# A change to a kernel

A Trainium2 kernel in raw Bass. Each change is traced through the code before it is run; then its result is given, and at the end why.

## The inputs

The reference program's inputs, by name, type and shape:

~~~text
x: float32 [16, 64, 512]
ctx_4096: float32 [16, 64, 512]
fside_Bx32xSxS2_0: float32 [16, 32, 64, 64]
mask_1x1xSxS2_ff0: float32 [1, 1, 64, 64]
mask_BxSxS2_bk0: bool [16, 64, 64]
L0_xattn_q_proj_w: float32 [4096, 512]
L0_xattn_k_proj_w: float32 [1024, 512]
L0_xattn_v_proj_w: float32 [1024, 512]
L0_xattn_o_proj_w: float32 [512, 4096]
L0_xattn_q_norm_w: float32 [128]
L0_xattn_k_norm_w: float32 [128]
L0_ffn_weight: float32 [512, 512]
L0_ffn_bias: float32 [512]
L0_ffn_gate_w: float32 [8, 512]
L0_ffn_in_channel_scale: float32 [8, 512]
L0_ffn_out_channel_scale: float32 [8, 512]
L1_xattn_Wq: float32 [512, 512]
L1_xattn_bq: float32 [512]
L1_xattn_Wk: float32 [512, 512]
L1_xattn_bk: float32 [512]
L1_ffn_W_base: float32 [512, 512]
L1_ffn_b_base: float32 [512]
L1_ffn_enc0: float32 [32, 512]
L1_ffn_enc1: float32 [8, 512]
L1_ffn_coefs0: float32 [3, 512, 32]
L1_ffn_coefs1: float32 [3, 512, 8]
L1_ffn_mask0: bool [3, 512, 32]
L1_ffn_mask1: bool [3, 512, 8]
L2_xattn_Wq: float32 [512, 4096]
L2_xattn_Wk: float32 [512, 4096]
L2_xattn_Wv: float32 [512, 4096]
L2_xattn_Wo: float32 [4096, 512]
L2_ffn_W_base: float32 [512, 512]
L2_ffn_b_base: float32 [512]
L2_ffn_W_gate: float32 [8, 512]
L2_ffn_W_thr: float32 [512]
L2_ffn_b_thr: float32 [1]
L2_ffn_A_w: float32 [8, 16, 512]
L2_ffn_B_w: float32 [8, 512, 16]
L3_xattn_Wq: float32 [512, 4096]
L3_xattn_Wk: float32 [512, 512]
L3_xattn_Wv: float32 [512, 512]
L3_xattn_Wo: float32 [4096, 512]
L3_ffn_W_base: float32 [512, 512]
L3_ffn_b_base: float32 [512]
L3_ffn_W_router: float32 [8, 512]
L3_ffn_A: float32 [8, 16, 512]
L3_ffn_B: float32 [8, 512, 16]
~~~

## The kernel

This version passes the check below. Parts that the changes do not touch are left out, as marked.

~~~python
import math
from contextlib import ExitStack
import concourse.bass as bass
from concourse import mybir
FP32 = mybir.dt.float32
FP16 = mybir.dt.float16
BF16 = mybir.dt.bfloat16
U8 = mybir.dt.uint8
U32 = mybir.dt.uint32
ALU = mybir.AluOpType
ACT = mybir.ActivationFunctionType
AX = mybir.AxisListType
RMAX = bass.bass_isa.ReduceOp.max
P = 128
B, S, D = 16, 64, 512
TOK = B * S
TILES = TOK // P
KC = D // P
HG = 4
GROUPS = 8
UNITS = GROUPS * TILES
SCALE = 1.0 / math.sqrt(P)
EPS = 1e-5
LARGE = 1.0e30
FLOOR = 1.0e25
C_W = 2048.0
C_X = 31.0
C_N = 64.0
E8, R16 = 8, 16
R40 = 40
def at(t, per, plus):
    if isinstance(t, int):
        return per * t + plus
    r, d = t
    return r * (2 * per) + (per * d + plus)
class Signal:
    def __init__(self, sem, base=0):
        self.sem, self.base = sem, base
    def by(self, value):
        if isinstance(value, int):
            value = max(value, 0)
        return self.sem, value + self.base
class Chain:
    def __init__(self, signal):
        self.own, self.sem, self.count, self.base, self.per = signal, signal.sem, 0, 0, 0
    def next(self, t=0):
        self.count += 1
        return self.own.by(at(t, self.per, self.base + self.count) if self.per else self.base + self.count)
    def start_periods(self, first, per):
        self.base, self.per, self.count = self.base + self.count - first * per, per, 0
    def next_period(self, check=True):
        assert not check or self.count == self.per, (self.count, self.per)
        self.count = 0
    def end_periods(self, t):
        self.base, self.per = self.base + self.per * t, 0
def mm3(pe, out, lhs, rhs, first=True, last=True):
    pe.matmul(out, lhs[0], rhs[0], start=first, stop=False)
    pe.matmul(out, lhs[0], rhs[1], start=False, stop=False)
    return pe.matmul(out, lhs[1], rhs[0], start=False, stop=last)
def parity(t):
    return (t if isinstance(t, int) else t[1]) % 2
class Attention:
    CHAIN = {"dve": {0: 0, 2: 16, 3: 8}, "pool": {0: 23, 2: 17, 3: 12}}
# ... lines 64 to 70 stand in the diff
        self.per_slot = {6: [2, 2, 1, 1], 12: [3] * 4, 4: [1] * 4}[self.NT]
        self.pre = ["q", "k", "v"] if layer != 3 else ["k", "v", "q"]
        self.kinds = ["o", "q", "k", "v"] if layer != 3 else ["o", "q"]
        self.NP, self.NK = len(self.pre), len(self.kinds)
        names = ["raw0", "raw1", "w_ss", "w_tot", "w_scale", "w_hi", "w_lo", "misc", "misc_read",
                 "proj", "proj_hi", "proj_lo", "scores", "biased", "top", "exped", "rinv", "probs",
                 "turned", "turned_hi", "turned_lo", "mixed", "mixed_hi", "mixed_lo", "outp", "xadd",
                 "stat", "rstd", "xn", "xt", "xt_hi", "xt_lo", "dve", "pool"]
        names += {0: ["k_tot", "k_rs", "k_n", "k_nhi", "k_nlo", "q_tot", "q_rs"],
                  2: ["bias0", "bias1", "bias_sum", "masks"],
                  3: ["kv", "kv_hi", "kv_lo", "ctx_in", "ctx_hi", "ctx_lo", "kv_scale"]}[layer]
        self.misc_per = self.NK + (6 if layer == 0 else 0)
        slabs = self.NP + 7 * self.NK + 1
        totals = dict.fromkeys(("w_ss", "w_tot", "w_scale", "w_hi", "w_lo"), slabs)
        totals |= {"raw0": 16 * ((slabs + 1) // 2), "raw1": 16 * (slabs // 2), "stat": 1, "rstd": 1}
        totals |= dict.fromkeys(("misc", "misc_read"), self.NP + 7 * self.misc_per + 1 + (6 if layer == 0 else 0))
        totals |= dict.fromkeys(("proj", "proj_hi", "proj_lo"), 16 * self.NT)
        totals |= dict.fromkeys(("xn", "xt", "xt_hi", "xt_lo"), TILES)
        totals |= dict.fromkeys(("scores", "top", "exped", "rinv", "probs", "turned", "turned_hi", "turned_lo",
                                 "mixed", "mixed_hi", "mixed_lo", "outp", "xadd"), UNITS)
        totals |= {"biased": 0 if layer == 3 else UNITS}
        self.s = k.signals(f"a{layer}", names, totals)
    def events(self, t):
        ok = lambda b: t is None or 0 <= 8 * t + b < UNITS
        kinds = {7: 1, 8: 0}.get(t, self.NK)
        out, tile, misc = [], 0, 0
        for slot in range(8):
# ... lines 98 to 142 stand in the diff
                out.append(("tile", todo.pop(0), slot // 4))
        return out
    def periods(self, eng, emit, chain=None, per=0):
        emit(0, self.events(0))
        if chain:
            chain.start_periods(1, per)
        with eng.Fori(0, 3) as r:
            for d in (1, 2):
                emit((r, d), self.events(None))
                if chain:
                    chain.next_period()
        emit(7, self.events(7))
        if chain:
            chain.next_period(False)
        emit(8, self.events(8))
        if chain:
            chain.end_periods(8)
    def group(self, t, b):
        return (parity(t) + b // 8) % 2
    def slab(self, kind, par, part):
        k = self.k
        if kind == "o":
            return k.wo[:, par, part]
        if kind == "q" or self.layer == 2:
            return k.wproj[:, "qkv".index(kind), par, part]
        if self.layer == 0:
            return k.wsmall[:, "qkv".index(kind) - 1, par, part]
        return k.wproj[:, 0, 1, part] if kind == "k" else k.wo[:, 1, part]
    def raw(self, j, kind):
        if self.layer == 0 and kind in "kv":
            return self.k.raw[:, j % 2, 0:512].rearrange("p (c n) -> p c n", c=KC)
        return self.k.raw[:, j % 2, :].rearrange("p (c n) -> p c n", c=KC)
    def xt(self, part, c, lo, n):
        return self.k.xt[:, part, c, lo:lo + n]
    def sp(self, sp):
        k, s = self.k, self.s
        raws = (s["raw0"], s["raw1"])
        def load(kind, g, j, free):
            sp.wait_ge(*s["w_lo"].by(free))
            src = self.dram[kind]
            if kind in "kv" and self.layer == 3:
                src = src[0]
            elif isinstance(g, int):
                src = src[g]
            else:
                src = src[bass.ds(g, 1)].rearrange("o p n -> (o p) n")
            dst = k.raw[:, j % 2, 0:src.shape[-1]]
            sp.dma_start(dst, src).then_inc(raws[j % 2].sem, 16)
        if self.layer == 2:
            sp.dma_start(k.mask_u8[:, :, :], self.dram["mask"]).then_inc(s["masks"].sem, 16)
        for j, kind in enumerate(self.pre):
            load(kind, 0, j, j - 1)
        if self.layer == 3:
            sp.wait_ge(*self.before.by(self.before_count))
            sp.dma_start(k.ctx_in[:, :, :], self.dram["ctx_t"]).then_inc(s["ctx_in"].sem, 16)
        def bias(t, b):
            if isinstance(t, int):
                n = 8 * t + b
                src = self.dram["bias"][n]
                free = n - 1
# ... lines 203 to 208 left out
        def emit(t, events):
            kinds = {7: 1, 8: 0}.get(t, self.NK) if isinstance(t, int) else self.NK
            for slot in range(8):
                if self.layer == 2 and (not isinstance(t, int) or 0 <= 8 * t + slot - 4 < UNITS):
                    bias(t, slot - 4)
                if slot % 2 == 0 and slot // 2 < kinds:
                    n, kind = slot // 2, self.kinds[slot // 2]
# ... lines 216 to 219 left out
    def act(self, act):
# ... lines 221 to 224 left out
        def squares(kind, j, par, raw_count, free=None):
# ... lines 226 to 261 left out
        def emit(t, events):
            for e in events:
                if e[0] == "w_squares":
                    n, kind = e[1], self.kinds[e[1]]
# ... lines 266 to 270 left out
                    else:
                        par, free = 1 - parity(t), (s["proj"], at(t, 2 * self.NT, 0))
# ... lines 273 to 277 left out
                elif e[0] == "w_convert":
                    n, kind = e[1], self.kinds[e[1]]
                    par = parity(t) if kind == "o" else 1 - parity(t)
                    convert(kind, self.NP + n + self.NK * parity(t), par, at(t, self.NK, self.NP + n + 1))
                elif e[0] == "tile":
                    _, m, part = e
                    name = self.tiles[m - self.NT * part]
                    count = at(t, 2 * self.NT, m + 1)
# ... lines 286 to 290 left out
                    if self.layer == 0 and name == "K0":
# ... lines 292 to 296 left out
                        ins.then_inc(s["proj_hi"].sem, 1)
                        continue
                    if self.layer == 0 and name[0] == "Q":
                        if name == "Q0":
# ... lines 301 to 305 left out
                    act.activation(self.dest(name, part, 0), self.shaped(src), ACT.Copy).then_inc(s["proj_hi"].sem, 1)
                elif e[0] == "k_turn":
                    _, misc, part = e
                    act.wait_ge(*s["misc"].by(at(t, self.misc_per, self.NP + misc + 1)))
                    act.activation(k.dest("K0", part, 0), bank[7][:, :], ACT.Copy,
                                   scale=k.wqk[:, 0:1]).then_inc(s["k_nhi"].sem, 1)
                elif e[0] == "q_sum":
                    _, misc, part = e
                    act.wait_ge(*s["misc"].by(at(t, self.misc_per, self.NP + misc + 1)))
                    act.activation(k.qrow[:, :], bank[7][:, :], ACT.Copy).then_inc(s["misc_read"].sem, 1)
                elif e[0] == "scores":
                    b = e[1]
                    act.wait_ge(*s["top"].by(at(t, 8, b + 1)))
                    act.wait_ge(*s["turned"].by(at(t, 8, b - 1)))
                    for h in range(HG):
# ... lines 321 to 349 left out
    def mix_src(self):
        if self.layer == 3:
            return self.k.bank[5][:, :].rearrange("p (b h n) -> p b h n", b=2, h=HG)
        return self.k.bank[5][:, :]
    def mix_dst(self, b, part):
        a = self.k.A[:, b % 2, part, :]
        if self.layer == 3:
            return a.rearrange("p (h b n) -> p b h n", b=2, h=HG)
        return a
    def pe(self, pe):
        k, s, bank = self.k, self.s, self.k.bank
        pe.wait_ge(*self.before.by(self.before_count))
        def w_sum(j, ss_count, free):
            pe.wait_ge(*s["misc_read"].by(free))
            pe.wait_ge(*s["w_ss"].by(ss_count))
            pe.matmul(bank[7][:, 0:1], k.ones[:, :], k.w_ss[:, j % 2:j % 2 + 1],
                      start=True, stop=True).then_inc(s["misc"].sem, 1)
        for j in range(self.NP):
            w_sum(j, j + 1, j)
# ... lines 369 to 377 left out
            pe.wait_ge(*s["ctx_lo"].by(4))
            for m in range(32):
                pe.wait_ge(*s["kv_lo"].by(m - 1))
                for c in range(KC):
                    if m < 16:
                        kvh, q4 = m // 4, m % 4
                        lhs = [self.slab("k", 0, i)[:, c, kvh * P:(kvh + 1) * P] for i in range(2)]
                        rhs = [k.hid[:, i, c, q4 * 4:q4 * 4 + 4, :] for i in range(2)]
                    else:
                        b = m - 16
                        lhs = [k.hid[:, i, c, b, :] for i in range(2)]
                        rhs = [self.slab("v", 0, i)[:, c, :] for i in range(2)]
                    ins = mm3(pe, bank[m % 2][:, :], lhs, rhs, c == 0, c == KC - 1)
                ins.then_inc(s["kv"].sem, 1)
            pe.wait_ge(*s["kv_lo"].by(32))
        def emit(t, events):
            par = parity(t)
            for e in events:
                if e[0] == "w_sum":
                    _, n, misc = e
                    w_sum(self.NP + n + self.NK * par, at(t, self.NK, self.NP + n + 1),
                          at(t, self.misc_per, self.NP + misc))
                elif e[0] == "tile":
                    _, m, part = e
                    name = self.tiles[m - self.NT * part]
                    if m == 0:
                        pe.wait_ge(*s["w_lo"].by(at(t, self.NK, self.NP - (self.layer != 3))))
                    if name == "V0":
                        pe.wait_ge(*s["w_lo"].by(at(t, self.NK, self.NP)))
                    pe.wait_ge(*s["proj_lo"].by(at(t, 2 * self.NT, m - 1)))
                    h = int(name[1])
                    if name[0] in "KV" and self.layer == 0:
                        for tt in range(4):
                            for c in range(KC):
                                lhs = [k.ct[:, i, c, (part * 4 + tt) * P:(part * 4 + tt + 1) * P] for i in range(2)]
                                rhs = [self.slab(name[0].lower(), par, i)[:, c, :] for i in range(2)]
                                ins = mm3(pe, bank[m % 2][:, tt * P:(tt + 1) * P], lhs, rhs, c == 0, c == KC - 1)
                        ins.then_inc(s["proj"].sem, 1)
                        continue
                    for c in range(KC):
                        if name[0] == "V":
                            lhs = [k.ct[:, i, c, (part * 4 + h) * P:(part * 4 + h + 1) * P] for i in range(2)]
                            rhs = [self.slab("v", par, i)[:, c, :] for i in range(2)]
                        else:
                            kind = name[0].lower()
                            lhs = [self.slab(kind, par, i)[:, c, h * P:(h + 1) * P] for i in range(2)]
                            if self.layer == 3:
                                rhs = [k.hid[:, i, c, part * 8:part * 8 + 8, S:2 * S] for i in range(2)]
                            else:
                                src = k.xt if kind == "q" else k.ct
                                rhs = [src[:, i, c, part * 512:(part + 1) * 512] for i in range(2)]
                        ins = mm3(pe, bank[m % 2][:, :], lhs, rhs, c == 0, c == KC - 1)
                    ins.then_inc(s["proj"].sem, 1)
                elif e[0] == "k_turn":
                    _, misc, part = e
                    pe.wait_ge(*s["misc_read"].by(at(t, self.misc_per, self.NP + misc)))
                    pe.wait_ge(*s["k_n"].by(at(t, 2, part + 1)))
                    for tt in range(4):
                        ins = pe.transpose(bank[7][:, tt * P:(tt + 1) * P], k.kraw[:, tt * P:(tt + 1) * P], k.ident[:, :])
                    ins.then_inc(s["misc"].sem, 1)
# ... lines 438 to 444 stand in the diff
                                            start=h + i == 0, stop=h + i == HG)
                    ins.then_inc(s["misc"].sem, 1)
                elif e[0] == "q_turn":
                    _, misc, part = e
                    pe.wait_ge(*s["misc_read"].by(at(t, self.misc_per, self.NP + misc)))
                    for tt in range(4):
                        ins = pe.transpose(bank[7][:, tt * P:(tt + 1) * P], k.qrow[:, tt * P:(tt + 1) * P],
                                           k.ident[:, :])
                    ins.then_inc(s["misc"].sem, 1)
                elif e[0] == "scores":
                    b = e[1]
                    hf, pt = (b // 4) % 2, b % 4
                    pe.wait_ge(*(s["exped"] if self.layer == 3 else s["biased"]).by(at(t, 8, b - 1)))
                    out = bank[2 + b % 2]
                    if b % 4 == 0:
                        need = {0: 5, 2: 8, 3: 4}[self.layer]
                        pe.wait_ge(*s["proj_lo"].by(at(t, 2 * self.NT, self.NT * (b // 4) + need)))
                        if self.layer == 0:
                            pe.wait_ge(*s["k_nlo"].by(at(t, 2, b // 4 + 1)))
                    for j in range(4):
                        if self.layer == 3:
                            b2, hp = j // 2, j % 2
                            lhs = [k.q3[:, i, hf, hp, pt * 2 + b2].rearrange("p h n -> p (h n)") for i in range(2)]
                            rhs = [self.keys3(t, b, i, b2) for i in range(2)]
                        else:
                            kh = 0 if self.layer == 0 else j
                            lhs = [k.Q[:, i, hf, j, pt * P:(pt + 1) * P] for i in range(2)]
                            rhs = [k.K[:, i, hf, kh, pt * P:(pt + 1) * P] for i in range(2)]
                        ins = mm3(pe, out[:, j * P:(j + 1) * P], lhs, rhs)
                    ins.then_inc(s["scores"].sem, 1)
                elif e[0] == "turn":
                    b = e[1]
                    pe.wait_ge(*s["turned_lo"].by(at(t, 8, b)))
                    pe.wait_ge(*s["probs"].by(at(t, 8, b + 1)))
                    for j in range(4):
                        ins = pe.transpose(bank[4][:, j * P:(j + 1) * P], k.E[:, b % 2, j * P:(j + 1) * P], k.ident[:, :])
                    ins.then_inc(s["turned"].sem, 1)
                elif e[0] == "mix":
                    b = e[1]
                    hf, pt = (b // 4) % 2, b % 4
                    pe.wait_ge(*s["mixed_lo"].by(at(t, 8, b)))
                    pe.wait_ge(*s["turned_lo"].by(at(t, 8, b + 1)))
                    if b % 4 == 0 and self.layer != 3:
                        pe.wait_ge(*s["proj_lo"].by(at(t, 2 * self.NT, self.NT * (b // 4) + self.NT)))
                    out = bank[5]
                    pt_ = k.PT[:, b % 2]
                    if self.layer == 0:
                        lhs = [k.V[:, i, hf, 0, pt * P:(pt + 1) * P] for i in range(2)]
                        ins = mm3(pe, out[:, :], lhs, [pt_[:, i, :] for i in range(2)])
                    elif self.layer == 2:
                        for h in range(4):
                            cols = slice(h * P, (h + 1) * P)
                            ins = mm3(pe, out[:, cols], [k.V[:, i, hf, pt, cols] for i in range(2)],
                                      [pt_[:, i, cols] for i in range(2)])
                    else:
                        for b2 in range(2):
                            cols = slice(b2 * 256, (b2 + 1) * 256)
                            ins = mm3(pe, out[:, cols], [self.values3(t, b, i, b2) for i in range(2)],
                                      [pt_[:, i, cols] for i in range(2)])
                    ins.then_inc(s["mixed"].sem, 1)
                elif e[0] == "out":
                    b = e[1]
                    g = self.group(t, b)
                    pe.wait_ge(*s["xadd"].by(at(t, 8, b)))
# ... lines 509 to 530 left out
    def dve(self, dve):
# ... lines 532 to 534 left out
        def total(count):
            dve.wait_ge(*s["misc"].by(count))
        def w_total(j, count):
            dve.wait_ge(*s["misc"].by(count))
# ... lines 539 to 550 left out
            dve.wait_ge(*s["masks"].by(16))
            dve.tensor_scalar(k.mask2[:, :, :], k.mask_u8[:, :, :], -1.0, LARGE, ALU.add, ALU.mult)\
               .then_inc(s["masks"].sem, 1)
        if self.layer == 3:
            dve.wait_ge(*s["kv_scale"].by(1))
            for h in range(4):
                dve.wait_ge(*s["ctx_hi"].by(h + 1))
                dve.scalar_tensor_tensor(out=k.hid_ctx(1, h), in0=k.ctx_in_view(h),
                                         scalar=k.joint[:, 0:1], in1=k.hid_ctx(0, h),
                                         op0=ALU.mult, op1=ALU.subtract).then_inc(s["ctx_lo"].sem, 1)
        dve.wait_ge(*s["rstd"].by(1))
        def norm(t):
            dve.wait_ge(*s["xt"].by(t - 1))
            dve.tensor_scalar(k.Sm[:, t % 2, :], k.x[:, t, :], k.mv[:, t, 0:1], k.rstd[:, t:t + 1],
                              ALU.subtract, ALU.mult).then_inc(s["xn"].sem, 1)
        norm(0)
        for t in range(TILES):
            if t + 1 < TILES:
                norm(t + 1)
            dve.wait_ge(*s["xt_hi"].by(t + 1))
            if self.layer == 3:
                dve.tensor_tensor(k.hid_lat(1, t),
                                  bank[t % 2][:, :].rearrange("p (c b n) -> p c b n", c=KC, b=2),
                                  k.hid_lat(0, t), ALU.subtract).then_inc(s["xt_lo"].sem, 1)
            else:
                dve.tensor_tensor(k.xt[:, 1, :, t * P:(t + 1) * P],
                                  bank[t % 2][:, :].rearrange("p (c n) -> p c n", c=KC),
                                  k.xt[:, 0, :, t * P:(t + 1) * P], ALU.subtract).then_inc(s["xt_lo"].sem, 1)
        if self.layer == 2:
            dve.wait_ge(*s["xt"].by(TILES))
            dve.memset(k.Sm[:, :, :], -LARGE).then_inc(ch.sem, 1)
            dve.wait_ge(*ch.next())
        if self.layer == 3:
            for m in range(32):
                dve.wait_ge(*s["kv_hi"].by(m + 1))
                dve.tensor_tensor(k.kv3(m, 1), bank[m % 2][:, :], k.kv3(m, 0), ALU.subtract).then_inc(s["kv_lo"].sem, 1)
        def emit(t, events):
            par = parity(t)
            for e in events:
                if e[0] == "w_sum":
                    _, n, misc = e
                    w_total(self.NP + n + self.NK * par, at(t, self.misc_per, self.NP + misc + 1))
                elif e[0] == "w_convert":
                    n, kind = e[1], self.kinds[e[1]]
                    low(kind, self.NP + n + self.NK * par, par if kind == "o" else 1 - par,
                        at(t, self.NK, self.NP + n + 1))
                elif e[0] == "tile":
                    _, m, part = e
                    name = self.tiles[m - self.NT * part]
                    dve.wait_ge(*s["proj_hi"].by(at(t, 2 * self.NT, m + 1)))
                    if self.layer == 0 and name == "K0":
                        dve.wait_ge(*s["k_nlo"].by(at(t, 2, part)))
                        dve.tensor_copy(k.kraw[:, :], bank[m % 2][:, :]).then_inc(s["proj_lo"].sem, 1)
                    else:
                        ins = dve.tensor_tensor(self.dest(name, part, 1), self.shaped(bank[m % 2][:, :]),
                                                self.dest(name, part, 0), ALU.subtract)
                        if self.layer == 0 and name[0] == "Q":
                            h = int(name[1])
                            ins = dve.tensor_tensor(k.q_parts[:, 1, h, :], k.qsq[:, h, :], k.q_parts[:, 0, h, :],
                                                    ALU.subtract)
# ... lines 611 to 624 stand in the diff
                    _, misc, part = e
                    dve.wait_ge(*s["k_nhi"].by(at(t, 2, part + 1)))
                    dve.scalar_tensor_tensor(out=k.dest("K0", part, 1), in0=bank[7][:, :], scalar=k.wqk[:, 0:1],
                                             in1=k.dest("K0", part, 0), op0=ALU.mult,
                                             op1=ALU.subtract).then_inc(s["k_nlo"].sem, 1)
                    dve.wait_ge(*s["k_nlo"].by(at(t, 2, part + 1)))
                    dve.tensor_copy(k.peak[:, 5:6], k.peak[:, 4:5]).then_inc(s["misc_read"].sem, 1)
                elif e[0] == "q_turn":
                    _, misc, part = e
                    dve.wait_ge(*s["misc"].by(at(t, self.misc_per, self.NP + misc + 1)))
                    dve.wait_ge(*s["q_rs"].by(at(t, 2, part)))
                    dve.tensor_scalar(k.qtot[:, :].rearrange("p (t h) -> p t h", t=4),
                                      bank[7][:, :].rearrange("p (t n) -> p t n", t=4)[:, :, 0:HG], 1.0 / P, k.eps_q[:, par:par + 1],
                                      ALU.mult, ALU.add).then_inc(s["q_tot"].sem, 1)
                    dve.wait_ge(*s["q_tot"].by(at(t, 2, part + 1)))
                    dve.tensor_copy(k.qtot2[:, :], k.qtot[:, :]).then_inc(s["misc_read"].sem, 1)
                elif e[0] == "scores":
                    b = e[1]
                    i2, g = b % 2, self.group(t, b)
                    pair = b % 8
                    dve.wait_ge(*s["scores"].by(at(t, 8, b + 1)))
                    src = bank[2 + i2]
                    if self.layer == 3:
                        dve.wait_ge(*s["exped"].by(at(t, 8, b - 1)))
                        dve.tensor_reduce(k.nmax[:, i2, :], src[:, :].rearrange("p (h n) -> p h n", h=HG),
                                          AX.X, ALU.max, negate=True).then_inc(ch.sem, 1)
                        dve.wait_ge(*ch.next(t))
                        dve.tensor_scalar(k.nmax2[:, i2, :], k.nmax[:, i2, :], k.qk[:, g:g + 1], None, ALU.mult)\
                           .then_inc(s["top"].sem, 1)
                        continue
                    dve.wait_ge(*s["exped"].by(at(t, 8, b - 1)))
                    if self.layer == 0:
                        if b % 4 == 0:
                            dve.wait_ge(*s["q_rs"].by(at(t, 2, b // 4 + 1)))
                        hf = (b // 4) % 2
                        for h in range(HG):
                            cols = slice(h * P, (h + 1) * P)
                            i = (b % 4) * HG + h
                            ins = dve.scalar_tensor_tensor(out=k.Sm[:, i2, cols], in0=src[:, cols],
                                                           scalar=k.rq[:, hf, i:i + 1], in1=k.mask0[:, :],
                                                           op0=ALU.mult, op1=ALU.add)
                        ins.then_inc(s["biased"].sem, 1)
                    else:
                        dve.wait_ge(*s["bias_sum"].by(at(t, 8, b + 1)))
                        blk = lambda v, q, n: v[q * S:(q + 1) * S, :].rearrange("p (h n) -> p h n", h=HG)[:, :, n]
                        for q in range(2):
                            own = slice(q * S, (q + 1) * S)
                            ins = dve.scalar_tensor_tensor(
                                out=blk(k.Sm[:, i2, :], q, own), in0=blk(src, q, own),
                                scalar=k.qk[own, g:g + 1], in1=blk(k.bias_in[:, i2, :], q, slice(0, S)),
                                op0=ALU.mult, op1=ALU.add)
                        ins.then_inc(s["biased"].sem, 1)
                    dve.wait_ge(*s["biased"].by(at(t, 8, b + 1)))
                    ins = dve.tensor_reduce(k.nmax[:, i2, :], k.Sm[:, i2, :].rearrange("p (h n) -> p h n", h=HG),
                                            AX.X, ALU.max, negate=True)
                    if self.layer == 2:
                        ins.then_inc(ch.sem, 1)
                        dve.wait_ge(*ch.next(t))
                        ins = dve.tensor_scalar(k.nmax[:, i2, :], k.nmax[:, i2, :], FLOOR, None, ALU.min)
                    ins.then_inc(s["top"].sem, 1)
# ... lines 685 to 703 left out
                elif e[0] == "out":
# ... lines 705 to 707 left out
                    dve.scalar_tensor_tensor(out=k.x[:, pair, :], in0=bank[6][:, :], scalar=k.osc[:, g:g + 1],
                                             in1=k.x[:, pair, :], op0=ALU.mult, op1=ALU.add).then_inc(s["xadd"].sem, 1)
        self.periods(dve, emit, ch, self.CHAIN["dve"][self.layer])
    def pool(self, pool):
# ... lines 712 to 714 left out
        def tt(out, a, b, op, t=0, sem=None):
            ins = pool.tensor_tensor(out, a, b, op)
            if sem is None:
                ins.then_inc(ch.sem, 1)
                pool.wait_ge(*ch.next(t))
            else:
                ins.then_inc(sem.sem, 1)
        def scales(kind, j, par, count, t=0):
            pool.wait_ge(*s["misc_read"].by(count))
            i = slice(j % 2, j % 2 + 1)
            tot, sc = k.w_tot[:, i], k.w_scale[:, i]
            kp = slice(par, par + 1)
            inv = k.inv["qkvo".index(kind)][:, kp]
            tt(sc, tot, k.c_mhalf, ALU.pow, t)
            tt(inv, tot, k.c_half, ALU.pow, t)
            tt(inv, inv, k.c_icw, ALU.mult, t)
            last = lambda: tt(sc, sc, k.c_cw, ALU.mult, t, s["w_scale"])
            if self.layer == 0 and kind in "qk":
                tt(k.tmp, sc, k.c_cw, ALU.mult, t)
                if kind == "k":
                    tt(k.tmp, k.tmp, k.s_c[:, 0:1], ALU.mult, t)
                tt(k.tmp, k.tmp, k.tmp, ALU.mult, t)
                tt((k.eps_q if kind == "q" else k.eps_k)[:, kp], k.tmp, k.c_eps, ALU.mult, t)
            if self.layer == 2 and kind == "k":
                tt(k.tmp, inv, k.inv[0][:, kp], ALU.mult, t)
                tt(k.tmp, k.tmp, k.inv_c[:, 0:1], ALU.mult, t)
                tt(k.qk[:, kp], k.tmp, k.c_scale, ALU.mult, t)
            if self.layer == 3 and kind == "q":
                tt(k.tmp, inv, k.inv[1][:, 0:1], ALU.mult, t)
                tt(k.tmp, k.tmp, k.joint[:, 1:2], ALU.mult, t)
                tt(k.tmp, k.tmp, k.joint[:, 1:2], ALU.mult, t)
                tt(k.qk[:, kp], k.tmp, k.c_scale, ALU.mult, t)
            if kind == "o":
                if self.layer == 3:
                    tt(k.tmp, inv, k.inv[2][:, 0:1], ALU.mult, t)
                    tt(k.osc[:, kp], k.tmp, k.joint[:, 1:2], ALU.mult, t)
                else:
                    tt(k.tmp, inv, k.inv[2][:, kp], ALU.mult, t)
                    tt(k.osc[:, kp], k.tmp, k.inv_c[:, 0:1], ALU.mult, t)
            last()
        if self.layer == 3:
            a, b = k.joint[:, 0:1], k.joint[:, 1:2]
            pool.tensor_scalar(a, k.s_c[:, 0:1], 1.0, None, ALU.min).then_inc(ch.sem, 1)
            pool.wait_ge(*ch.next())
            tt(b, a, k.c_mhalf, ALU.pow)
            tt(b, b, b, ALU.mult, 0, s["kv_scale"])
        pool.wait_ge(*s["stat"].by(1))
        if self.layer == 3:
            tt(k.rstd[:, :], k.var[:, :], k.c_mhalf.broadcast_to([P, 8]), ALU.pow)
            tt(k.rstd[:, :], k.rstd[:, :], k.joint[:, 0:1].broadcast_to([P, 8]), ALU.mult, 0, s["rstd"])
        else:
            tt(k.rstd[:, :], k.var[:, :], k.c_mhalf.broadcast_to([P, 8]), ALU.pow, 0, s["rstd"])
        for j, kind in enumerate(self.pre):
            pool.wait_ge(*s["w_lo"].by(j - 1))
            scales(kind, j, 0, j + 1)
        if self.layer == 2:
            pool.wait_ge(*s["masks"].by(17))
        def emit(t, events):
            par = parity(t)
            for e in events:
                if e[0] == "w_sum":
# ... lines 776 to 782 stand in the diff
                    scales(kind, self.NP + n + self.NK * par, pp, at(t, self.misc_per, self.NP + misc + 1), t)
                elif e[0] == "k_rms":
                    part = e[1]
                    pool.wait_ge(*s["k_tot"].by(at(t, 2, part + 1)))
                    pool.wait_ge(*s["k_n"].by(at(t, 2, part)))
                    tt(k.krs[:, :], k.ktot[:, :], k.c_mhalf.broadcast_to([P, 4]), ALU.pow, t, s["k_rs"])
                elif e[0] == "q_turn":
                    _, misc, part = e
                    pool.wait_ge(*s["misc_read"].by(at(t, self.misc_per, self.NP + misc + 1)))
                    pool.wait_ge(*s["biased"].by(at(t, 8, 4 * part - 4)))
                    tt(k.rq[:, part, :], k.qtot2[:, :], k.c_mhalf.broadcast_to([P, 16]), ALU.pow, t)
                    tt(k.rq[:, part, :], k.rq[:, part, :], k.kscale[:, 0:1].broadcast_to([P, 16]), ALU.mult, t, s["q_rs"])
                elif e[0] == "scores" and self.layer == 2:
                    b = e[1]
                    i2, pair = b % 2, b % 8
                    pool.wait_ge(*(s["bias0"], s["bias1"])[i2].by(at(t, 64, 16 * (b // 2 + 1))))
                    bias = k.bias_in[:, i2, :].rearrange("p (h n) -> p h n", h=HG)
                    mask = k.mask2[:, pair:pair + 1, :].broadcast_to([P, HG, S])
                    tt(bias, bias, mask, ALU.add, t, s["bias_sum"])
                elif e[0] == "rinv":
                    b = e[1]
                    pool.wait_ge(*s["rinv"].by(at(t, 8, b + 1)))
                    E = k.E[:, b % 2, :].rearrange("p (h n) -> p h n", h=HG)
                    r = k.rinv[:, b % 2, :].rearrange("p (h o) -> p h o", o=1).broadcast_to([P, HG, P])
                    tt(E, E, r, ALU.mult, t, s["probs"])
        self.periods(pool, emit, ch, self.CHAIN["pool"][self.layer])
class Front:
    NAMES = ["stat", "rstd", "xn", "xt", "xt_s", "dve", "pool", "act", "w", "x"]
    def __init__(self, k, name, names, before, before_count, dram):
        self.k, self.dram, self.before, self.before_count = k, dram, before, before_count
        totals = {"stat": 1, "rstd": 1, "xn": TILES, "xt": TILES, "xt_s": TILES, "x": TILES, "xb": TILES}
        self.s = k.signals(name, self.NAMES + names, totals)
    def begin(self, eng):
        eng.wait_ge(*self.before.by(self.before_count))
    def pool_front(self, pool):
        k, s = self.k, self.s
        pool.wait_ge(*s["stat"].by(1))
        pool.tensor_tensor(k.rstd[:, :], k.var[:, :], k.c_mhalf.broadcast_to([P, 8]), ALU.pow).then_inc(s["rstd"].sem, 1)
    def dve_front(self, dve, ch):
        k, s = self.k, self.s
        k.ln_stats(dve, ch, s)
        dve.wait_ge(*s["rstd"].by(1))
        for t in range(TILES):
            dve.tensor_scalar(k.xn[:, t, :], k.x[:, t, :], k.mv[:, t, 0:1], k.rstd[:, t:t + 1],
                              ALU.subtract, ALU.mult).then_inc(s["xn"].sem, 1)
    def pe_front(self, pe):
        k, s = self.k, self.s
        for t in range(TILES):
            pe.wait_ge(*s["xn"].by(t + 1))
            pe.wait_ge(*s["xt_s"].by(t - 1))
            for c in range(KC):
                ins = pe.transpose(k.bank[t % 2][:, c * P:(c + 1) * P], k.xn[:, t, c * P:(c + 1) * P], k.ident[:, :])
            ins.then_inc(s["xt"].sem, 1)
    def act_front(self, act):
        k, s = self.k, self.s
        for t in range(TILES):
            act.wait_ge(*s["xt"].by(t + 1))
            act.activation(k.xtf[:, :, t * P:(t + 1) * P],
                           k.bank[t % 2][:, :].rearrange("p (c n) -> p c n", c=KC), ACT.Copy).then_inc(s["xt_s"].sem, 1)
    def pool_bias(self, pool, bias):
        k, s = self.k, self.s
# ... lines 844 to 848 left out
class BinaryFFN(Front):
    def __init__(self, k, before, count, dram):
        super().__init__(k, "f0", ["xb", "sign", "lg", "top", "ex", "route", "rt", "rt_s", "insc",
# ... lines 852 to 872 left out
    def act(self, act):
# ... lines 874 to 876 left out
        act.wait_ge(*s["top"].by(1))
# ... lines 878 to 954 left out
class NarrowAttention(Front):
    def __init__(self, k, before, count, dram):
        super().__init__(k, "x1", ["proj", "proj_s", "scores", "biased", "top", "ex", "rinv", "probs",
# ... lines 958 to 969 left out
    def pool(self, pool):
# ... lines 971 to 973 left out
        for j in range(2):
            pool.wait_ge(*s["rinv"].by(j + 1))
            E = k.E[:, j, :].rearrange("p (h n) -> p h n", h=HG)
            pool.tensor_tensor(E, E, bc(k.rinv[:, j, :], P), ALU.mult).then_inc(s["probs"].sem, 1)
    def act(self, act):
# ... lines 979 to 991 left out
        for j in range(2):
            act.wait_ge(*s["top"].by(j + 1))
# ... lines 994 to 1001 left out
    def dve(self, dve):
# ... lines 1003 to 1006 left out
        for j in range(2):
            dve.wait_ge(*s["scores"].by(j + 1))
            Sm = k.Sm[:, j, :].rearrange("p (h n) -> p h n", h=HG)
            dve.scalar_tensor_tensor(out=Sm, in0=bank[4 + j][:, :].rearrange("p (h n) -> p h n", h=HG),
                                     scalar=1.0 / math.sqrt(D),
                                     in1=k.blocks[:, :].rearrange("p (o n) -> p o n", o=1).broadcast_to([P, HG, P]),
                                     op0=ALU.mult, op1=ALU.add).then_inc(ch.sem, 1)
            dve.wait_ge(*ch.next())
            dve.tensor_reduce(k.nmax[:, j, :], Sm, AX.X, ALU.max, negate=True).then_inc(s["top"].sem, 1)
# ... lines 1016 to 1126 left out
class AdapterFFN(Front):
    def __init__(self, k, layer, before, count, dram):
        super().__init__(k, f"f{layer}", ["xb", "lg", "top", "ex", "iota", "h", "hw", "ht", "ht_s", "main", "out"],
                         before, count, dram)
        self.layer, self.G = layer, 9 if layer == 2 else 8
# ... lines 1132 to 1144 left out
    def sp(self, sp):
# ... lines 1146 to 1149 left out
        if self.layer == 2:
            loads.append((self.bthr[:, :], d["bthr"].partition_broadcast(P)))
# ... lines 1152 to 1171 left out
    def act(self, act):
# ... lines 1173 to 1175 left out
        act.wait_ge(*s["top"].by(1))
# ... lines 1177 to 1220 left out
    def gates3(self, dve, ch):
# ... lines 1222 to 1236 left out
        dve.tensor_tensor(self.z[:, 0:8], col(m3, 1), col(m3, 0), ALU.subtract).then_inc(s["top"].sem, 1)
# ... lines 1238 to 1310 left out
class Setup:
# ... lines 1312 to 1365 left out
    def pool(self, pool):
# ... lines 1367 to 1371 left out
        for h in range(HG):
# ... lines 1373 to 1401 left out
class Kernel:
    def __init__(self, nc, ctx):
# ... lines 1404 to 1416 left out
        self.Q = h(0, 4096).rearrange("p (i f h n) -> p i f h n", i=2, f=2, h=HG)
        self.q3 = h(0, 4096).rearrange("p (i f g b h n) -> p i f g b h n", i=2, f=2, g=2, b=8, h=2)
        self.K = h(4096, 4096).rearrange("p (i f h n) -> p i f h n", i=2, f=2, h=HG)
        self.V = h(8192, 4096).rearrange("p (i f h n) -> p i f h n", i=2, f=2, h=HG)
# ... lines 1421 to 1425 left out
        self.qsq, self.qrow = self.view(18432, [HG, 512]), self.view(21520, [512])
        self.q_parts = self.arena[:, 22032:24080].bitcast(BF16).rearrange("p (i h n) -> p i h n", i=2, h=HG)
        self.select = sb("select", [P, HG, P], BF16)
# ... lines 1429 to 1451 left out
        self.nmax, self.nmax2, self.rsum, self.rinv = (sb(n, [P, 2, HG]) for n in ("nmax", "nmax2", "rsum", "rinv"))
# ... lines 1453 to 1499 left out
    def softmax8(self, dve, ch, s, lg, f):
# ... lines 1501 to 1505 left out
        dve.tensor_tensor(z3, lg, bc(f.nm[:, :], E8), ALU.add).then_inc(s["top"].sem, 1)
# ... lines 1507 to 1511 left out
def build(nc, d, out):
    with ExitStack() as ctx:
# ... lines 1514 to 1516 left out
        f0 = BinaryFFN(k, a0.s["xadd"], UNITS, d["f0"])
# ... lines 1518 to 1520 left out
        f2 = AdapterFFN(k, 2, a2.s["xadd"], UNITS, d["f2"])
        a3 = Attention(k, 3, d["a3"], f2.s["x"], TILES)
        d["f3"]["out"] = out
        f3 = AdapterFFN(k, 3, a3.s["xadd"], UNITS, d["f3"])
# ... lines 1525 to 1556 left out
def kernel(**inputs):
# ... lines 1558 to 1566 left out
        return nc.dram_tensor(name, a.shape, mybir.dt.from_np(a.dtype), kind="ExternalInput").ap()
# ... lines 1568 to 1577 left out
    d = {
# ... lines 1579 to 1593 left out
        "a2": {"q": dram("a2_q", slabs(i["L2_xattn_Wq"], 512)), "k": dram("a2_k", slabs(i["L2_xattn_Wk"], 512)),
               "v": dram("a2_v", slabs(i["L2_xattn_Wv"], 512)), "o": dram("a2_o", rows(i["L2_xattn_Wo"])),
               "mask": dram("mask2_in", i["mask_BxSxS2_bk0"].reshape(TILES, P, S).transpose(1, 0, 2)),
               "bias": dram("bias2", i["fside_Bx32xSxS2_0"].reshape(TILES, 2, GROUPS, HG, S, S)
                            .transpose(2, 0, 1, 4, 3, 5).reshape(UNITS, P, HG * S))},
# ... lines 1599 to 1622 left out
~~~

## The check

Each version is built for the chip and then run in the instruction-level simulator with its race detector on. The run must end, and the outputs must be finite and agree with the reference within bounds. A version can fail by a data race, a semaphore race, a deadlock, NaN or inf, wrong values, a read of memory that it has not written, or a refusal by the build. The simulator fills memory that was never written with NaN and refuses most reads of bytes that still belong to an earlier tile.

## Change 1, to the kernel above

~~~diff
--- before.py
+++ after.py
@@ -64,7 +64,7 @@
     def __init__(self, k, layer, dram, before, before_count):
         self.k, self.layer, self.dram = k, layer, dram
         self.before, self.before_count = before, before_count
-        self.tiles = {0: ["K0", "Q0", "Q1", "Q2", "Q3", "V0"],
+        self.tiles = {0: ["Q0", "Q1", "Q2", "Q3", "K0", "V0"],
                       2: [f"{w}{h}" for w in "QKV" for h in range(4)],
                       3: [f"Q{h}" for h in range(4)]}[layer]
         self.NT = len(self.tiles)
@@ -98,45 +98,46 @@
             b = slot - 4
             todo = [] if t == 8 else list(range(tile, tile + self.per_slot[slot % 4]))
             tile += len(todo)
-            wide_heads = self.layer != 0 or t == 8
-            third = not wide_heads and slot % 4 == 2
-            last = not wide_heads and slot % 4 == 3
-            weights = slot // 2 < kinds
+            if self.layer == 0:
+                made = {1: 0, 2: 1, 5: 2, 6: 3}.get(slot)
+                squared = {0: 0, 1: 1, 4: 2, 5: 3}.get(slot)
+            else:
+                made = slot // 2 if slot % 2 else None
+                squared = None if slot % 2 else slot // 2
+            made = made if made is not None and made < kinds else None
+            squared = squared if squared is not None and squared < kinds else None
+            normed = slot % 4 if self.layer == 0 and t != 8 else None
             if ok(b):
                 out.append(("scores", b))
-            if slot % 2 and weights and not last:
-                out.append(("w_sum", slot // 2, misc))
+            if made is not None:
+                out.append(("w_sum", made, misc))
                 misc += 1
-            if last:
+            if normed == 3:
                 out.append(("q_turn", misc, slot // 4))
                 misc += 1
-            if not wide_heads and slot % 4 == 1:
-                out.append(("k_rms", slot // 4))
+                out.append(("k_scale", slot // 4))
             if todo:
                 out.append(("tile", todo.pop(0), slot // 4))
-            if third:
-                out.append(("k_turn", misc, slot // 4))
-                misc += 1
             if ok(b):
                 out.append(("rinv", b))
-            if slot % 2 and weights and last:
-                out.append(("w_sum", slot // 2, misc))
-                misc += 1
-            if slot % 2 == 0 and weights:
-                out.append(("w_squares", slot // 2))
+            if squared is not None:
+                out.append(("w_squares", squared))
             if ok(b - 1):
                 out.append(("turn", b - 1))
             if todo:
                 out.append(("tile", todo.pop(0), slot // 4))
+            if normed == 2:
+                out.append(("q_sum", misc, slot // 4))
+                misc += 1
+            if normed == 3:
+                out.append(("k_turn", misc, slot // 4))
+                misc += 1
             if ok(b - 2):
                 out.append(("mix", b - 2))
-            if third:
-                out.append(("q_sum", misc, slot // 4))
-                misc += 1
-            if not wide_heads and slot % 4 == 1:
-                out.append(("k_scale", slot // 4))
-            if slot % 2 and weights:
-                out.append(("w_convert", slot // 2))
+            if normed == 2:
+                out.append(("k_rms", slot // 4))
+            if made is not None:
+                out.append(("w_convert", made))
             if ok(b - 3):
                 out.append(("out", b - 3))
             if todo:
@@ -438,7 +439,7 @@
                 elif e[0] == "q_sum":
                     _, misc, part = e
                     pe.wait_ge(*s["misc_read"].by(at(t, self.misc_per, self.NP + misc)))
-                    pe.wait_ge(*s["proj_lo"].by(at(t, 2 * self.NT, self.NT * part + 5)))
+                    pe.wait_ge(*s["proj_lo"].by(at(t, 2 * self.NT, self.NT * part + HG)))
                     for h in range(HG):
                         for i in range(2):
                             ins = pe.matmul(bank[7][:, :], k.select[:, h, :], k.q_parts[:, i, h, :],
@@ -611,14 +612,14 @@
                         ins.then_inc(s["proj_lo"].sem, 1)
                 elif e[0] == "k_rms":
                     part = e[1]
-                    dve.wait_ge(*s["proj_hi"].by(at(t, 2 * self.NT, self.NT * part + 1)))
+                    dve.wait_ge(*s["proj_hi"].by(at(t, 2 * self.NT, self.NT * part + HG + 1)))
                     dve.wait_ge(*s["k_rs"].by(at(t, 2, part)))
                     dve.tensor_scalar(k.ktot[:, :], k.ksum[:, :], 1.0 / P, k.eps_k[:, par:par + 1],
                                       ALU.mult, ALU.add).then_inc(s["k_tot"].sem, 1)
                 elif e[0] == "k_scale":
                     part = e[1]
                     dve.wait_ge(*s["k_rs"].by(at(t, 2, part + 1)))
-                    dve.wait_ge(*s["proj_lo"].by(at(t, 2 * self.NT, self.NT * part + 1)))
+                    dve.wait_ge(*s["proj_lo"].by(at(t, 2 * self.NT, self.NT * part + HG + 1)))
                     kr = k.kraw[:, :].rearrange("p (t n) -> p t n", t=4)
                     dve.tensor_tensor(kr, kr, bc(k.krs[:, :], P), ALU.mult).then_inc(s["k_n"].sem, 1)
                 elif e[0] == "k_turn":
@@ -776,7 +777,7 @@
                     _, n, misc = e
                     kind = self.kinds[n]
                     pp = par if kind == "o" else 1 - par
-                    pool.wait_ge(*(s["xadd"] if kind == "o" else s["top"]).by(at(t, 8, -7 if kind == "o" else 0)))
+                    pool.wait_ge(*(s["xadd"] if kind == "o" else s["top"]).by(at(t, 8, -7 if kind == "o" else -3 if self.layer == 0 else 0)))
                     if kind != "o" and self.layer == 3:
                         pool.wait_ge(*s["exped"].by(at(t, 8, 0)))
                     pool.wait_ge(*s["w_lo"].by(at(t, self.NK, self.NP + n - 1)))
~~~

### Trace

1. Hunks in order.
   - Layer 0's `self.tiles` becomes Q0..Q3, K0, V0, so K0 is m=4 (part 0) or m=10 (part 1). It stays in `bank[m % 2]` = bank 0.
   - `events` gets new slots for weights: `made` 1, 2, 5, 6 and `squared` 0, 1, 4, 5. `q_sum` and `k_rms` go to slots 2 and 6; `q_turn`, `k_scale` and `k_turn` go to slots 3 and 7. This renumbers bank 7 (`misc`, `misc_read`).
   - PE `q_sum` waits `proj_lo` at NT*part+4.
   - DVE `k_rms` waits `proj_hi` at NT*part+5, and `k_scale` waits `proj_lo` at NT*part+5.
   - Pool `w_sum` in layer 0 waits `top` at 8t-3 for q, k, v.

2. Other layers. `made = slot // 2 if slot % 2 else None` with the `kinds` bound repeats the old odd slots, and `squared` the even ones. `normed` is None, and scores, w_sum, tile, rinv, w_squares, turn, tile, mix, w_convert, out keep their order. The pool expression still gives 0 for them. Layers 2 and 3 are unchanged.

3. Bank 7 numbering by hand, middle trip. Slot 1: w_sum o 0. Slot 2: w_sum q 1, q_sum 2. Slot 3: q_turn 3, k_turn 4. Slot 5: w_sum k 5. Slot 6: w_sum v 6, q_sum 7. Slot 7: q_turn 8, k_turn 9. Ten events equal `misc_per` = NK+6. For t=7, kinds=1: o 0, q_sum 1, q_turn 2, k_turn 3, q_sum 4, q_turn 5, k_turn 6, which is seven and fits the total `+ 1 + 6`. At t=8 `normed` is None and kinds is 0, so there are none.

4. Can two increments of `misc_read` race, since ACT and DVE both make them? Each PE user waits `misc_read` ≥ NP+misc before writing bank 7, and each reader waits `misc` ≥ NP+misc+1, except DVE in k_turn, which waits `k_nhi` after ACT's read. At most one is outstanding, so increments are strictly serial. In k_turn, ACT reads bank 7, then `k_nhi` releases DVE, and DVE raises `misc_read` only after `k_nlo`. The two engines never read bank 7 together, so the PSUM collision the Trainium skill describes for two readers of a bank does not arise.

5. Tile order against weights. Q0 is now m=0 and waits `w_lo` ≥ 4t+2. Slabs arrive q, k, v first, then o, q, k, v per period, so 4t+2 covers both q and k of period t; V0 waits 4t+3. K0 needs no further wait. In period 0 Q0 reads `k.xt` as the first tile. The tile branch has no wait on `xt_lo`; it must come from the PE lines 369 to 377, left out. Layer 2 runs the same branch with Q0 first and its tile branch has no `xt` wait either, so the preamble cannot be keyed to K0 in this branch.

6. K path, part 0, t. PE K0 at slot 2 waits `proj_lo` ≥ 12t+3, so the previous bank-0 tile (Q2) is evacuated. ACT raises `proj_hi` to 12t+5; some of its lines are left out. DVE waits that and `k_nlo` ≥ 2t, copies `kraw`, and raises `proj_lo` to 12t+5. `k_rms` waits `proj_hi` ≥ 12t+5, exactly K0. `k_scale` waits `proj_lo` ≥ 12t+5, exactly the copy, and `k_rs` from the pool's slot-2 `k_rms`. PE `k_turn` waits `k_n` ≥ 2t+1. Scores b=0 at slot 4 wait `k_nlo` ≥ 2t+1 and `proj_lo` ≥ 12t+5: all four Q and K0. Is K overwritten while read? K half 0 was last read by scores b=-5 in slot 7 of t-1; PE k_turn comes later in PE program order, where the skill states matmuls complete in order, and ACT waits its `misc`.

7. Is `ksum` overwritten before `k_rms` reads it? Part 1's K0 (m=10) waits `proj_lo` ≥ 12t+9, raised by DVE after the slot-2 `k_rms`, which is earlier on DVE's FIFO. ACT's K0 waits `proj` before it writes, so the order holds.

8. Q path. `q_sum` waits `proj_lo` ≥ 12t+4; the DVE increment sits on the second op, which writes `q_parts[:, 1]`, and ACT's part 0 precedes it. The next Q0 matmul (slot 4) follows `q_sum` on PE, so ACT rewriting `q_parts` after `proj` is ordered. Q half 0 rewritten at slot 0 was last read at slot 7 of t-1, earlier on PE; half 1, read at slots 0 to 3, is rewritten from slot 4. `qrow` is written by ACT after PE's q_sum, which follows the earlier q_turn on PE. `qtot2` is guarded by `q_rs` ≥ 2t+part.

9. Does the relaxed pool wait open a race on `eps_q[:, 1 - par]`? Its reader is DVE `q_turn` of period t-1, the last in slot 7. `top` ≥ 8t-3 needs DVE's scores b=-4, slot 0 of period t, which first waits `q_rs` ≥ 2t (b//4+1 = 0), itself downstream of that q_turn. Closed. `eps_k[:, 1 - par]` is written from slot 5, and its reader ended in slot 6 of t-1. Had the value stayed 8t it would need slot 3's scores from a slot-2 pool event; at 8t-3 the need is slot 0, so no cycle.

10. Weight buffers with the closer pairs (slots 1, 2 and 5, 6). Pool q waits `w_lo` ≥ 4t+3, already met by v of t-1 at slot 6; v waits 4t+5, met by q's convert in slot 2. SP loads of v need q's convert (slot 2), before `w_squares` v at slot 5; loads of q need v of t-1. The slab of squares q, moved to slot 1, waits `proj` ≥ 12t, so all t-1 tiles have read it. The w_ss and w_tot guards (lines 226 to 261 and 539 to 550) are left out; they are handed slab counts, which the move does not renumber.

11. Is there a cycle in slot 3? DVE q_turn needs PE q_turn, which needs ACT's slot-2 q_sum. PE q_sum needs Q3's low part from slot 1. PE `turn` b-1 needs pool `rinv` of slot 2, which follows pool w_sum q, needing DVE's slot-2 total: earlier. DVE `k_scale` needs pool `k_rms`, the end of slot 2. PE V0 needs `proj_lo` ≥ 12t+4. DVE k_turn needs ACT k_turn, needing PE k_turn after k_scale, earlier on DVE. Pool q_turn waits `biased` ≥ 8t-4, slot 7 of t-1. DVE scores at slot 4 need that `q_rs`. No edge points forward.

12. Pool chain count: q 6, k 7, v 3, o 5, q_turn 2 makes 23, equal to `CHAIN`. The DVE has 0.

13. Weighing: no fault found. The riskiest new access is the earlier pool write of `eps_q`, closed by `top` at 8t-3 behind `q_rs`. Residual doubt lies in the hidden ACT lines for Q0 and K0. The forecast is that the version should pass.

Verdict before the run: it passes the check (chance of passing: 86 in 100).

### Result

The version passed the check.

## Why change 1 passed

A near version deadlocked:

~~~text
DeadlockException: Deadlock detected!
simulate(): machine quiescent with 16 timeline(s) still parked — deadlock:
  Core 0: PL waits for DVE, DVE waits for ACT, ACT waits for PL.
  The program has branches, so an instruction said to be still to come may never run.
  Core 0: PL is stuck at I-16993 (RegisterAlu, just before kernel.py:717): top (Sem132) is 7 and must be >= 8. DVE I-3662 (TensorReduce, kernel.py:679) adds 1 on each pass of its loop, and DVE is stuck in that loop at I-3761; 91 more instructions would add to it.
  Core 0: DVE is stuck at I-3761 (TensorScalarPtr, kernel.py:544): w_hi (Sem123) is 8 and must be >= 9. ACT I-818 (Activation, kernel.py:235) adds 1 on each pass 
~~~

From that version to this one:

~~~diff
--- before.py
+++ after.py
@@ -778,5 +778,5 @@
                     kind = self.kinds[n]
                     pp = par if kind == "o" else 1 - par
-                    pool.wait_ge(*(s["xadd"] if kind == "o" else s["top"]).by(at(t, 8, -7 if kind == "o" else 0)))
+                    pool.wait_ge(*(s["xadd"] if kind == "o" else s["top"]).by(at(t, 8, -7 if kind == "o" else -3 if self.layer == 0 else 0)))
                     if kind != "o" and self.layer == 3:
                         pool.wait_ge(*s["exped"].by(at(t, 8, 0)))
~~~

The riskiest line is the pool's new wait in `w_sum`, `-3 if self.layer == 0 else 0`. The new `made` table moves q's weight work to slot 2, so the pool's scaling, ACT's conversion and DVE's `w_convert` all belong to slot 2.

With the old 0 the pool asks for `top` ≥ 8t, which DVE supplies only in slot 3 (scores b=-1). DVE cannot leave slot 2 before `w_convert`, which needs ACT's high part, which needs the pool's scale.

The near version's message shows this. In period 1, slots 0 to 2 raise `top` from 4 to 7 and the pool needs 8. DVE is held with `w_hi` at 8 and needing 9: three slabs in advance, four in period 0, o, then q. ACT waiting for the pool closes the circle; the ACT wait itself is in left-out lines.

With -3 the pool needs 8t-3, that is 5, given by slot 0's scores. The lower value is still enough for `eps_q`: those scores follow `dve.wait_ge(*s["q_rs"].by(at(t, 2, b // 4 + 1)))`, which for b=-4 is 2t and so lies after the last `q_turn` that read the old value. The rule comes from the code and the message: a wait may not need a later event of an engine that is itself waiting for the waiter.

The trace in hindsight. The forecast was right. Step 9 decided it: it recounted `top` at 8t-3 to slot 0, tied it to `q_rs` ≥ 2t, and said that 8t would "need slot 3's scores from a slot-2 pool event", which is the near version's deadlock. No step that the forecast rests on is false. One clause of step 10 is wrong as written: the printed call hands `w_total` a bank 7 count, `at(t, self.misc_per, self.NP + misc + 1)`, which the move does renumber, and step 3 recounts it. The chain sum of 23, the ten `misc` events and the `proj_lo` counts all recount.

Steps 5, 6, 7, 8 and 10 lean on left-out lines: the `xt_lo` wait before Q0, ACT's tile branch, the `ksum` write, and the SP load guards. The pass settles these for the simulator; no run here shows the chip.

To carry over. When work is moved to an earlier slot of a schedule shared by several engines, recompute for each wait in it which slot raises the awaited count. If that slot is later on an engine that itself waits for this work, it deadlocks, and after a count is lowered the writer's waits together must still cover the last reader of what is overwritten.
